# A change to a kernel

A Trainium2 kernel in Tile. Each change is traced through the code before it is run; then its result is given, and at the end why.

## The inputs

From the reference program:

~~~python
kernel_name = 'mk_prb_d1_jaxref_r8_c0c512'
~~~

The reference program's inputs, by name, type and shape:

~~~text
L0_attn_hidden_states: float32 [2, 512, 512]
L0_attn_qkv_w: float32 [12288, 512]
L0_attn_out_w: float32 [512, 4096]
L0_attn_gate_w: float32 [4096, 512]
L0_attn_norm_w: float32 [4096]
L0_ffn_W_base: float32 [512, 512]
L0_ffn_b_base: float32 [512]
L0_ffn_W_router: float32 [8, 512]
L0_ffn_A: float32 [8, 16, 512]
L0_ffn_B: float32 [8, 512, 16]
~~~

## The kernel

This version passes the check below.

~~~python
from collections import defaultdict
from contextlib import ExitStack
import numpy as np
import concourse.bass as bass
import concourse.tile as tile
from concourse import mybir
from concourse._compat import with_exitstack
from concourse.masks import make_identity
F32 = mybir.dt.float32
AF = mybir.ActivationFunctionType
ALU = mybir.AluOpType
AX = mybir.AxisListType
PSUM = bass.MemoryType.PSUM
DRAM = bass.MemoryType.DRAM
P = 128
B, S, HID = 2, 512, 512
H, D = 32, 128
KC = HID // P
TB = S // P
NT = B * TB
HG = 4
NG = H // HG
NP = H // 2
NE, R = 8, 16
ER = NE * R
SCALING = 32 / R
EPS = 1e-5
LOWEST = -3.0e38
SLOPE = (1 / 2 ** (8 / H)) ** (np.arange(H) + 1.0) * (1.0 - 1 / (32 - 1 + 1e-5) + 1e-5)
BLOCK_DECAY = [float(x) for x in np.exp(-SLOPE * P).astype(np.float32)]
@with_exitstack
def attn_moe_kernel(ctx: ExitStack, tc: tile.TileContext, x, qk_w, v_w, gate_w, out_w, norm_w,
                    decay, base_w, base_b, router_a_w, lora_b, out):
    nc = tc.nc
    dram = ctx.enter_context(tc.tile_pool(name="dram", bufs=1, space=DRAM))
    keep = ctx.enter_context(tc.tile_pool(name="keep", bufs=1))
    ps = ctx.enter_context(tc.tile_pool(name="ps", bufs=1, space=PSUM))
    attention = ctx.enter_context(ExitStack())
    work = attention.enter_context(tc.tile_pool(name="work", bufs=1))
    projections = ctx.enter_context(ExitStack())
    def right(name):
        return projections.enter_context(tc.tile_pool(name=name, bufs=1, side="right"))
    seeded = [ps.tile([P, 512], F32, tag=f"sd{i}", name=f"sd{i}") for i in range(3)]
    banks = {"fr": 2, "sc": 2, "at": 1}
    def bank(tag):
        return ps.tile([P, 512], F32, tag=tag, name=f"ps_{tag}", bufs=banks[tag])
    RING = {"qk": (2, 5), "v": (1, 5), "gate": (1, 3), "scores": (1, 3), "gT": (1, 2), "sq": (1, 1)}
    def ring(tag, shape=None):
        n, bufs = RING[tag]
        return work.tile(shape or [P, n * 512], F32, tag=tag, name=tag, bufs=bufs)
    def mm(o, lhsT, rhs, start, stop):
        nc.tensor.matmul(o, lhsT, rhs, start=start, stop=stop)
    ssq = [keep.tile([P, S], F32, tag=f"ssq{b}", name=f"ssq{b}") for b in range(B)]
    ident = keep.tile([P, P], F32, tag="ident", name="ident")
    ones = keep.tile([P, 1], F32, tag="ones", name="ones")
    nw = keep.tile([P, H], F32, tag="nw", name="nw")
    g_kept = [dram.tile([P, 2, 2, B, S // 2], F32, tag=f"g_kept{p}", name=f"g_kept{p}") for p in range(NP)]
    v_kept, gate_kept = ([dram.tile([P, 2, HG, B, S], F32, tag=f"{n}_kept{i}", name=f"{n}_kept{i}")
                          for i in range(NG // 2)] for n in ("v", "gate"))
    x_kept, x_base = (dram.tile([P, NT, HID], F32, tag=n, name=n) for n in ("x_kept", "x_base"))
    routed = dram.tile([P, NT, NE + ER], F32, tag="routed", name="routed")
    def inv_sqrt(sp, mean_sq, n, name, scale=None):
        a = sp.tile([P, n], F32, tag=f"{name}a", name=f"{name}a")
        y = sp.tile([P, n], F32, tag=f"{name}y", name=f"{name}y")
        z = sp.tile([P, n], F32, tag=f"{name}z", name=f"{name}z")
        if scale is None:
            nc.vector.tensor_scalar_add(a, mean_sq, EPS)
        else:
            nc.vector.tensor_scalar(a, mean_sq, scale, EPS, ALU.mult, ALU.add)
        nc.scalar.activation(z, a, AF.Sqrt)
        nc.vector.reciprocal(y, z)
        nc.vector.tensor_tensor(z, y, y, ALU.mult)
        nc.vector.tensor_tensor(z, z, a, ALU.mult)
        nc.vector.tensor_scalar(z, z, -0.5, 1.5, ALU.mult, ALU.add)
        nc.vector.tensor_tensor(y, y, z, ALU.mult)
        return y
    xs = right("xs")
    aw = right("aw")
    VG = 2 * (NG // 2)
    NSET = VG + NG
    blocks, sums2, operand = {}, {}, {}
    def kind(n):
        return 2 if n >= VG else n % 2
    def load_block(n, fo, ko):
        t = blocks[n, fo, ko] = aw.tile([P, 2, 2, 256], F32, tag="raw", name="raw", bufs=5)
        ks = slice(2 * ko, 2 * ko + 2)
        for i in range(2):
            if kind(n) == 0:
                nc.sync.dma_start(t[:, i], v_w[n - n % 2 + i][:, ks, fo * 256 : (fo + 1) * 256])
            elif kind(n) == 1:
                h = 4 * (n - n % 2) + 4 * i + 2 * fo
                nc.sync.dma_start(t[:, i], gate_w[h : h + 2, :, ks, :].rearrange("f p k d -> p f (k d)"))
            else:
                nc.sync.dma_start(t[:, :, i, :],
                                  qk_w[4 * (n - VG) + 2 * fo + i][:, :, ks, :].rearrange("p u k d -> p u (k d)"))
    def inner(n, block, fi, ki):
        x_, y_ = (ki, fi) if kind(n) == 0 else (fi, ki)
        return block[:, :, x_, y_ * P : (y_ + 1) * P]
    def encode(n, q):
        def outer(k, a, b, op):
            t = sums2[n, k] = aw.tile([P, 2, 2, 256], F32, tag="s", name="s", bufs=3)
            nc.gpsimd.tensor_tensor(t, a, b, op)
        b = {(i, j): blocks.get((n, i, j)) for i in range(2) for j in range(2)}
        if q == 6:
            outer(1, b[1, 0], b[1, 1], ALU.add)
            yield
            outer(2, sums2[n, 1], b[0, 0], ALU.subtract)
            yield
        elif q == 7:
            outer(3, b[0, 0], b[1, 0], ALU.subtract)
        elif q == 3:
            t = sums2[n, 4] = sums2[n, 2]
            nc.gpsimd.tensor_tensor(t, b[0, 1], t, ALU.subtract)
        for _ in range(1 if q == 6 else 3):
            yield
        block = {1: b[0, 0], 2: b[0, 1], 3: sums2.get((n, 4)), 4: b[1, 1], 5: sums2.get((n, 1)),
                 6: sums2.get((n, 2)), 7: sums2.get((n, 3))}[q]
        a11, a12, a21, a22 = (inner(n, block, i, j) for i in range(2) for j in range(2))
        e = aw.tile([P, 4, 2, P], F32, tag="e", name="e", bufs=3)
        nc.gpsimd.tensor_tensor(e[:, 0], a21, a22, ALU.add)
        yield
        nc.gpsimd.tensor_tensor(e[:, 1], e[:, 0], a11, ALU.subtract)
        yield
        nc.gpsimd.tensor_tensor(e[:, 2], a11, a21, ALU.subtract)
        yield
        nc.gpsimd.tensor_tensor(e[:, 3], a12, e[:, 1], ALU.subtract)
        operand[n, q] = {1: a11, 2: a12, 3: e[:, 3], 4: a22, 5: e[:, 0], 6: e[:, 1], 7: e[:, 2]}
    rounds = []
    for n in range(NSET):
        start = {0: [(0, 1), (1, 1), (0, 6)], 1: [(0, 4), (1, 6)]}.get(n, [(n, 1), (n - 1, 4), (n, 6)])
        rounds += start + [(n, q) for q in (2, 5, 7, 3)]
    rounds.append((NSET - 1, 4))
    xnT = xs.tile([P, KC, S], F32, tag="xnT", name="xnT")
    b22 = xs.tile([P, 2, S], F32, tag="b22", name="b22")
    xsum = [xs.tile([P, 2, S], F32, tag=f"xsum{i}", name=f"xsum{i}") for i in range(4)]
    xt = [xs.tile([P, 4, S // 2], F32, tag=f"xt{q}", name=f"xt{q}") for q in range(1, 8)]
    b11, b21 = xnT[:, 0:2], xnT[:, 2:4]
    b12 = ring("qk", [P, 2, S])
    with tc.tile_pool(name="setup", bufs=1, side="right") as sp:
        x_sb = [sp.tile([P, HID], F32, tag=f"x{t}", name=f"x{t}") for t in range(NT)]
        make_identity(nc, ident)
        nc.gpsimd.memset(ones, 1.0)
        wra = sp.tile([P, KC, NE + ER], F32, tag="wra", name="wra")
        wbase = sp.tile([P, KC, HID], F32, tag="wbase", name="wbase")
        for t in range(NT):
            nc.sync.dma_start(x_sb[t], x[t * P : (t + 1) * P, :])
            if t == 2:
                nc.sync.dma_start(wra, router_a_w)
        load_block(0, 0, 0)
        nc.sync.dma_start(wbase, base_w)
        for fo, ko in ((1, 0), (1, 1), (0, 1)):
            load_block(0, fo, ko)
        load_block(1, 0, 0)
        nc.sync.dma_start(nw, norm_w)
        for i in range(2):
            for _ in encode(*rounds[i]):
                pass
        nc.gpsimd.tensor_scalar(nw, nw, 0.5, None, ALU.mult)
        def tokens(t, c):
            b, tt = divmod(t, TB)
            of = slice(tt * P, (tt + 1) * P)
            return xnT[:, c, of] if b == 0 else b12[:, c, of] if c < 2 else b22[:, c - 2, of]
        ra_sb = sp.tile([P, NT, NE + ER], F32, tag="ra_sb", name="ra_sb")
        stats = sp.tile([P, NT, 6], F32, tag="stats", name="stats")
        mv = sp.tile([P, NT, 2], F32, tag="mv", name="mv")
        for g, ts in enumerate(((0,), (1, 2), (3, 4, 5), (6, 7))):
            for t in ts:
                nc.vector.bn_stats(stats[:, t, :], x_sb[t])
                nc.vector.bn_aggr(mv[:, t, :], stats[:, t, :])
            rstd = inv_sqrt(sp, mv[:, ts[0] : ts[-1] + 1, 1], len(ts), f"ln{g}")
            for i, t in enumerate(ts):
                b, tt = divmod(t, TB)
                of = slice(tt * P, (tt + 1) * P)
                xn = ring("gate")
                nc.vector.tensor_scalar(xn, x_sb[t], mv[:, t, 0:1], rstd[:, i : i + 1],
                                        ALU.subtract, ALU.mult)
                tp = bank("fr")
                for c in range(KC):
                    nc.tensor.transpose(tp[:, c * P : (c + 1) * P], xn[:, c * P : (c + 1) * P], ident)
                tp = tp.rearrange("p (c s) -> p c s", c=KC)
                if b == 0:
                    nc.scalar.copy(xnT[:, :, of], tp)
                else:
                    nc.scalar.copy(b12[:, :, of], tp[:, 0:2])
                    nc.scalar.copy(b22[:, :, of], tp[:, 2:4])
                ra = bank("sc")
                for c in range(KC):
                    mm(ra[:, : NE + ER], tokens(t, c), wra[:, c, :], c == 0, c == KC - 1)
                nc.scalar.copy(ra_sb[:, t, :], ra[:, : NE + ER])
        nc.sync.dma_start(routed, ra_sb)
        nc.vector.tensor_tensor(xsum[0], b12, b11, ALU.subtract)
        nc.vector.tensor_tensor(xsum[1], b22, xsum[0], ALU.subtract)
        nc.vector.tensor_tensor(xsum[2], b22, b12, ALU.subtract)
        nc.vector.tensor_tensor(xsum[3], b21, xsum[1], ALU.subtract)
        xo = dict(zip(range(1, 8), (b11, b21, b22, xsum[3], xsum[0], xsum[1], xsum[2])))
        HB = S // 2
        for q in (1, 6, 2, 5, 7, 3, 4):
            i11, i12, i21, i22 = (xo[q][:, c, j * HB : (j + 1) * HB] for c in range(2) for j in range(2))
            t = xt[q - 1]
            nc.vector.tensor_tensor(t[:, 0], i12, i11, ALU.subtract)
            nc.vector.tensor_tensor(t[:, 1], i22, t[:, 0], ALU.subtract)
            nc.vector.tensor_tensor(t[:, 2], i22, i12, ALU.subtract)
            nc.vector.tensor_tensor(t[:, 3], i21, t[:, 1], ALU.subtract)
        for t in range(NT):
            bp = seeded[t % 3]
            for c in range(KC):
                mm(bp, tokens(t, c), wbase[:, c, :], c == 0, c == KC - 1)
            o = ring("scores")
            nc.scalar.copy(o, bp)
            nc.sync.dma_start(x_base[:, t, :], o)
    aw2 = right("aw2")
    state_of = {}
    outer_sums = {}
    def temp(tag):
        return aw2.tile([P, 512], F32, tag=tag, name=tag, bufs=1 if tag.endswith("2") else 2)
    def inner_product(o, r, i, first):
        n, q = rounds[r]
        a = operand[n, q][i]
        x_ = {1: xo[q][:, 0, :HB], 2: xo[q][:, 1, :HB], 3: xo[q][:, 1, HB:], 4: xt[q - 1][:, 3],
              5: xt[q - 1][:, 0], 6: xt[q - 1][:, 1], 7: xt[q - 1][:, 2]}[i]
        for u in range(2):
            if kind(n) == 0:
                nc.tensor.matmul(o.rearrange("p (g j d) -> p j g d", g=2, j=2)[:, u], x_[:, u * P : (u + 1) * P],
                                 a, start=first and u == 0, stop=True, skip_group_check=True)
            else:
                nc.tensor.matmul(o[:, u * HB : (u + 1) * HB], a[:, u], x_, start=first and u == 0, stop=True,
                                 skip_group_check=True)
    ADDED = {1: [(None, "x1")], 6: [("x1", "u2")], 5: [("u2", "u4")], 7: [("u2", "u3"), ("u4", (1, 1))],
             2: [("x1", (0, 0))], 3: [("u4", (0, 1))], 4: [("u3", (1, 0))]}
    qk = {}
    def place(n, fo, to, ij):
        fi, ti = divmod(ij, 2)
        if kind(n) < 2:
            return ring("v")
        item = 4 * (n - VG) + 2 * fo + fi, to
        if item not in qk:
            qk[item] = ring("qk", [P, 2, S])
        return qk[item][:, :, ti * HB : (ti + 1) * HB]
    def result(n, fo, to, ij, v):
        fi, ti = divmod(ij, 2)
        if kind(n) == 1:
            nc.scalar.activation(v, v, AF.Tanh, scale=0.5)
        else:
            nc.scalar.activation(v, v, AF.Silu)
        if kind(n) < 2:
            kept = (v_kept, gate_kept)[kind(n)][n // 2]
            nc.sync.dma_start(kept[:, :, 2 * fo + fi, to, ti * HB : (ti + 1) * HB],
                              v.rearrange("p (u y) -> p u y", u=2))
        elif ij in (1, 2):
            complete((4 * (n - VG) + 2 * fo + fi, to))
    def after(r, i):
        n, q = rounds[r]
        st = state_of[r]
        adds = ADDED[q]
        def put(ij, v, more):
            for (_, to), t in zip(adds, more):
                new = isinstance(to, str)
                o = outer_sums[n, to][ij] if new else place(n, *to, ij)
                def halves(t):
                    return t.rearrange("p (u y) -> p u y", u=2) if len(o.shape) == 3 else t
                if t is None:
                    nc.scalar.copy(o, v)
                else:
                    nc.vector.tensor_tensor(o, halves(v), halves(t), ALU.add)
                if not new:
                    result(n, *to, ij, o)
        def addends(ij):
            return [outer_sums[n, src][ij] if src else None for src, _ in adds]
        def taken(tag, v, ij):
            got = []
            for j, t in enumerate(addends(ij)):
                o = temp(tag + "2" * j)
                if t is None:
                    nc.scalar.copy(o, v)
                else:
                    nc.vector.tensor_tensor(o, v, t, ALU.add)
                got.append(o)
            return got
        if i == 1:
            st["pb"] = seeded[0]
            nc.scalar.copy(st["pb"], st["pa"])
        elif i == 5:
            if len(adds) == 1:
                st["y"] = taken("y", st["pc"], 3)
            else:
                st["y"] = temp("y")
                nc.scalar.copy(st["y"], st["pc"])
        elif i == 2:
            put(0, st["pa"], addends(0))
        elif i == 6:
            st["pd"] = seeded[1 + r % 2]
            nc.scalar.copy(st["pd"], st["pb"])
            st["w"] = taken("w", st["pb"], 1)
        elif i == 3:
            put(1, st["pc"], st["w"])
        elif i == 7:
            if len(adds) == 1:
                put(3, st["pd"], st["y"])
            else:
                c = temp("w2")
                nc.vector.tensor_tensor(c, st["pd"], st["y"], ALU.add)
                put(3, c, addends(3))
        elif i == 4:
            put(2, st["pd"], addends(2))
    moe = {}
    def route():
        f = work.tile([P, 4, NT, NE], F32, tag="squares", name="squares", bufs=2)
        g = work.tile([P, 8, NT], F32, tag="kd", name="kd", bufs=2)
        lg, prio, hit1, hit2 = (f[:, i] for i in range(4))
        c1, m2, c2, w1, w2 = (g[:, i] for i in range(5))
        hl = moe["hl"] = ring("qk", [P, NT, NE, R])
        nc.sync.dma_start(lg, routed[:, :, :NE])
        nc.sync.dma_start(hl, routed[:, :, NE:].rearrange("p t (e r) -> p t e r", e=NE))
        for e in range(NE):
            nc.gpsimd.memset(prio[:, :, e : e + 1], float(NE - e))
        def wide(v):
            return v.unsqueeze(2).to_broadcast([P, NT, NE])
        def largest(m, c, hit):
            nc.vector.tensor_reduce(m, lg, AX.X, ALU.max)
            nc.vector.tensor_tensor(hit, lg, wide(m), ALU.is_equal)
            nc.vector.tensor_tensor(hit, hit, prio, ALU.mult)
            nc.vector.tensor_reduce(c, hit, AX.X, ALU.max)
            nc.vector.tensor_tensor(hit, hit, wide(c), ALU.is_equal)
        m1 = temp("w")[:, :NT]
        largest(m1, c1, hit1)
        nc.vector.scalar_tensor_tensor(lg, hit1, LOWEST, lg, ALU.mult, ALU.add)
        largest(m2, c2, hit2)
        nc.vector.tensor_tensor(w2, m1, m2, ALU.subtract)
        nc.scalar.activation(w2, w2, AF.Tanh, scale=0.5)
        nc.vector.tensor_scalar(w1, w2, SCALING / 2, SCALING / 2, ALU.mult, ALU.add)
        nc.vector.tensor_scalar(w2, w2, -SCALING / 2, SCALING / 2, ALU.mult, ALU.add)
        nc.vector.tensor_tensor(hit1, hit1, wide(w1), ALU.mult)
        nc.vector.tensor_tensor(hit2, hit2, wide(w2), ALU.mult)
        nc.vector.tensor_tensor(hit1, hit1, hit2, ALU.add)
        hl = hl.rearrange("p t e r -> p (t e) r")
        nc.vector.tensor_tensor(hl, hl, hit1.rearrange("p t e -> p (t e)").unsqueeze(2).to_broadcast([P, NT * NE, R]),
                                ALU.mult)
    def transpose_experts():
        hT = moe["hT"] = ring("qk", [P, NT, P])
        moe["wlb"], moe["bias"] = ring("scores"), ring("scores")
        nc.sync.dma_start(moe["wlb"], lora_b)
        nc.sync.dma_start(moe["bias"], base_b.partition_broadcast(P))
        for q in range(2):
            tp = bank("at")
            for i in range(4):
                nc.tensor.transpose(tp[:, i * P : (i + 1) * P],
                                    moe["hl"][:, q * 4 + i].rearrange("p e r -> p (e r)"), ident)
            nc.scalar.copy(hT[:, 4 * q : 4 * q + 4, :], tp.rearrange("p (t n) -> p t n", t=4))
    def experts(t):
        o, x_ = ring("gate"), ring("gate")
        nc.sync.dma_start(o, x_base[:, t, :])
        nc.sync.dma_start(x_, x[t * P : (t + 1) * P, :])
        nc.gpsimd.tensor_tensor(o, o, moe["bias"], ALU.add)
        nc.gpsimd.tensor_tensor(o, o, x_, ALU.add)
        lp = bank("at")
        mm(lp, moe["hT"][:, t, :], moe["wlb"], True, True)
        nc.vector.tensor_tensor(o, o, lp, ALU.add)
        nc.sync.dma_start(x_kept[:, t, :], o)
    later = defaultdict(list)
    ready = {}
    items = []
    now = [0]
    seen = set()
    def complete(item):
        items.append(item)
        g = running[len(items) - 1] = attend(*item)
        ready[len(items) - 1] = now[0] + 4
        later[now[0] + 2].append(g)
        later[now[0] + 6].append(g)
    def attend(head, b):
        s_, u, f = head // 8, head // HG % 2, head % HG
        q, k = qk[head, b][:, 0], qk.pop((head, b))[:, 1]
        squares = work.tile([P, 4, TB - 1, 32], F32, tag="squares", name="squares", bufs=2)
        nc.vector.transpose(squares.rearrange("p c j d -> p j c d"), k[:, : (TB - 1) * P])
        kept = dram.tile([P, 4, TB - 1, 32], F32, tag="k_kept", name="k_kept", bufs=3)
        nc.sync.dma_start(kept, squares)
        mask = work.tile([P, 2, P], F32, tag="mask", name="mask", bufs=3)
        nc.sync.dma_start(mask[:, 0, :], decay[head][:, :P])
        nc.sync.dma_start(mask[:, 1, :], decay[head][P - 1, P : 2 * P].partition_broadcast(P))
        yield
        kt = work.tile([P, 4, TB - 1, 32], F32, tag="kt", name="kt", bufs=2)
        for c in range(4):
            nc.sync.dma_start(kt[32 * c : 32 * c + 32], kept[:, c].rearrange("(a i) j d -> i a j d", a=4))
        v = ring("v")
        nc.sync.dma_start(v, v_kept[s_][:, u, f, b, :])
        yield
        pc = bank("sc")
        for j in range(TB):
            mm(pc[:, j * P : (j + 1) * P], k[:, j * P : (j + 1) * P], q[:, j * P : (j + 1) * P], True, True)
        sc = ring("scores", [P, TB, P])
        nc.vector.tensor_tensor(sc, pc.rearrange("p (j n) -> p j n", j=TB),
                                mask[:, 0, :].unsqueeze(1).to_broadcast([P, TB, P]), ALU.mult)
        qd = work.tile([P, TB - 1, P], F32, tag="qd", name="qd", bufs=3)
        nc.gpsimd.tensor_tensor(qd, q[:, P:].rearrange("p (j n) -> p j n", j=TB - 1),
                                mask[:, 1, :].unsqueeze(1).to_broadcast([P, TB - 1, P]), ALU.mult)
        gate = ring("gate")
        nc.sync.dma_start(gate, gate_kept[s_][:, u, f, b, :])
        yield
        kd = work.tile([P, TB - 1, P], F32, tag="kd", name="kd", bufs=2)
        nc.scalar.activation(kd.rearrange("p j (a d) -> p a j d", a=4), kt, AF.Copy,
                             scale=mask[:, 0, P - 1 : P])
        yield
        pu = bank("sc")
        for j in range(TB - 1):
            mm(pu[:, j * P : (j + 1) * P], kd[:, j, :], v[:, j * P : (j + 1) * P], True, True)
        state = work.tile([P, TB - 1, D], F32, tag="state", name="state", bufs=2)
        nc.vector.tensor_copy(state[:, 0, :], pu[:, :P])
        for j in range(1, TB - 1):
            nc.vector.scalar_tensor_tensor(state[:, j, :], state[:, j - 1, :], BLOCK_DECAY[head],
                                           pu[:, j * P : (j + 1) * P], ALU.mult, ALU.add)
        yield
        pa = bank("at")
        for j in range(TB):
            o = pa[:, j * P : (j + 1) * P]
            mm(o, v[:, j * P : (j + 1) * P], sc[:, j, :], True, j == 0)
            if j:
                mm(o, state[:, j - 1, :], qd[:, j - 1, :], False, True)
        if b not in seen:
            seen.add(b)
            nc.scalar.activation(ssq[b], pa, AF.Square)
        else:
            sq = ring("sq")
            nc.scalar.activation(sq, pa, AF.Square)
            nc.gpsimd.tensor_tensor(ssq[b], ssq[b], sq, ALU.add)
        gT = ring("gT")
        nc.vector.scalar_tensor_tensor(gT, gate, 1.0, pa, ALU.add, ALU.mult)
        nc.sync.dma_start(g_kept[head // 2][:, :, head % 2, b, :], gT.rearrange("p (f s) -> p f s", f=2))
        yield
    running = {}
    ITEMS = H * B
    def stages():
        for i in range(ITEMS + 2):
            if i < ITEMS:
                while i not in ready or ready[i] > now[0]:
                    yield None
                next(running[i])
            if 1 <= i <= ITEMS:
                next(running[i - 1])
            if i < ITEMS:
                yield True
            if 1 <= i <= ITEMS:
                next(running[i - 1])
                yield True
            if i >= 2:
                next(running[i - 2])
                yield True
    stage = stages()
    SLOTS = ((0, 1), (0, 5), (0, 2), (1, 7), (0, 6), (0, 3), (1, 4))
    credit = 0.0
    in_order = ctx.enter_context(ExitStack())
    for k in range(7 * len(rounds) + 7):
        now[0] = k
        r0, m = divmod(k, 7)
        if m == 0:
            if r0 < len(rounds) and rounds[r0] == (VG, 1):
                in_order.enter_context(tc.manual_schedule(engines={
                    mybir.EngineType.PE, mybir.EngineType.Activation, mybir.EngineType.DVE, mybir.EngineType.Pool}))
            if r0 == 2:
                route()
            if r0 == 5:
                transpose_experts()
            if r0 in range(8, 8 + 3 * NT, 3):
                experts((r0 - 8) // 3)
            if r0 + 2 < len(rounds):
                coming = encode(*rounds[r0 + 2])
            if r0 < len(rounds):
                n, q = rounds[r0]
                state_of[r0] = {}
                for _, to in ADDED[q]:
                    if to == "u3":
                        outer_sums[n, to] = outer_sums[n, "u2"]
                    elif isinstance(to, str):
                        if (n, q) == (1, 1):
                            t = [ring("qk", [P, 2, 512]) for _ in range(2)]
                            outer_sums[n, to] = [t[ij // 2][:, ij % 2] for ij in range(4)]
                        else:
                            t = aw2.tile([P, 4, 512], F32, tag="sum", name="sum", bufs=3)
                            outer_sums[n, to] = [t[:, ij] for ij in range(4)]
                if n + 1 < NSET:
                    for fo, ko in {5: ((0, 0),), 7: ((1, 0), (1, 1)), 3: ((0, 1),)}.get(q, ()):
                        if (n + 1, fo, ko) not in blocks:
                            load_block(n + 1, fo, ko)
        for g in later.pop(k, ()):
            next(g)
        if r0 + 2 < len(rounds):
            next(coming, None)
        back, i = SLOTS[m]
        r = r0 - back
        if 0 <= r < len(rounds):
            st = state_of[r]
            if i in (1, 5):
                st["pa" if i == 1 else "pc"] = bank("fr" if kind(rounds[r][0]) == 2 or i == 1 else "sc")
            inner_product(st[{1: "pa", 2: "pa", 5: "pc", 3: "pc", 6: "pb", 7: "pd", 4: "pd"}[i]], r, i, i in (1, 5))
            after(r, i)
        if items:
            credit = min(credit + 24 / 49, 1.5)
            if credit >= 1 and next(stage):
                credit -= 1
    projections.close()
    HT, HO = S // 2, HID // 2
    gated_pool = right("gated_pool")
    w_o, gated, gsum, wsum = {}, {}, {}, {}
    FIRST, LAST = (1, 6, 5, 7), (2, 3, 4)
    def load_out_w(p):
        g, h = divmod(2 * p, HG)
        w = gated_pool.tile([P, 2, HID], F32, tag=f"wo{p}", name="wo")
        nc.sync.dma_start(w, out_w[g][:, h : h + 2, :])
        for j in range(2):
            nc.scalar.activation(w[:, j, :], w[:, j, :], AF.Copy, scale=nw[:, 2 * p + j : 2 * p + j + 1])
        w_o[p] = w
    def load_gated(f, p):
        gated[f, p] = gated_pool.tile([P, 2, B, HT], F32, tag="gated", name="gated", bufs=4)
        nc.sync.dma_start(gated[f, p], g_kept[p][:, f])
    def operands(f, p):
        a = gated[f, p]
        s = gsum[f, p] = gated_pool.tile([P, 4, HT], F32, tag="gsum", name="gsum", bufs=3)
        nc.vector.tensor_tensor(s[:, 0], a[:, 0, 1], a[:, 1, 1], ALU.add)
        nc.vector.tensor_tensor(s[:, 1], s[:, 0], a[:, 0, 0], ALU.subtract)
        nc.vector.tensor_tensor(s[:, 2], a[:, 0, 0], a[:, 0, 1], ALU.subtract)
        nc.vector.tensor_tensor(s[:, 3], a[:, 1, 0], s[:, 1], ALU.subtract)
        w = w_o[p]
        b11, b12, b21, b22 = w[:, 0, :HO], w[:, 0, HO:], w[:, 1, :HO], w[:, 1, HO:]
        t = wsum[f, p] = gated_pool.tile([P, 4, HO], F32, tag="wsum", name="wsum", bufs=3)
        nc.gpsimd.tensor_tensor(t[:, 0], b12, b11, ALU.subtract)
        nc.gpsimd.tensor_tensor(t[:, 1], b22, t[:, 0], ALU.subtract)
        nc.gpsimd.tensor_tensor(t[:, 2], b22, b12, ALU.subtract)
        nc.gpsimd.tensor_tensor(t[:, 3], b21, t[:, 1], ALU.subtract)
    def out_product(f, p, n, sums):
        a, s, w, t = gated[f, p], gsum[f, p], w_o[p], wsum[f, p]
        l, r = {1: (a[:, 0, 0], w[:, 0, :HO]), 2: (a[:, 1, 0], w[:, 1, :HO]), 3: (s[:, 3], w[:, 1, HO:]),
                4: (a[:, 1, 1], t[:, 3]), 5: (s[:, 0], t[:, 0]), 6: (s[:, 1], t[:, 1]),
                7: (s[:, 2], t[:, 2])}[n]
        for i in range(2):
            nc.tensor.matmul(sums[n][:, i * HO : (i + 1) * HO], l[:, i * P : (i + 1) * P], r,
                             start=p == 0 and i == 0, stop=p == NP - 1, skip_group_check=True)
    EARLY = 3
    sums = [{}, {}]
    early = iter([(i, n) for i in range(EARLY) for n in FIRST])
    for k in sorted(later):
        for g in later[k]:
            next(g)
    now[0] += 4
    for i in range(EARLY):
        load_gated(0, i)
        load_out_w(i)
    load_out_w(EARLY)
    left = 0
    while True:
        s_ = next(stage, "end")
        if s_ == "end":
            break
        if s_:
            left += 1
            if left == 3:
                sums[0].update({1: bank("fr"), 6: bank("fr"), 5: seeded[0], 7: seeded[1]})
                for i in range(EARLY):
                    operands(0, i)
            if left >= 5:
                for e in [next(early, None)]:
                    if e:
                        out_product(0, *e, sums[0])
    for e in early:
        out_product(0, *e, sums[0])
    in_order.close()
    attention.close()
    late = ctx.enter_context(tc.tile_pool(name="late", bufs=1))
    pr = bank("at")
    sums[0][2], sums[0][3], sums[0][4] = bank("sc"), bank("sc"), seeded[2]
    load_gated(0, EARLY)
    load_out_w(EARLY + 1)
    for i in range(EARLY):
        for n in LAST:
            out_product(0, i, n, sums[0])
        if i == 0:
            rms = []
            for b in range(B):
                for tt in range(TB):
                    mm(pr[:, b * TB + tt : b * TB + tt + 1], ssq[b][:, tt * P : (tt + 1) * P], ones, True, True)
            rms = inv_sqrt(late, pr[:, : B * TB], B * TB, "rms", 1.0 / (H * D))
    x_back = late.tile([P, NT, HID], F32, tag="x_back", name="x_back")
    todo = [(0, p) for p in range(EARLY, NP)] + [(1, p) for p in range(NP)]
    HELD = 3
    def finish(f, n, b, half, u, v):
        y = late.tile([P, 2, HO], F32, tag=f"y{n}", name=f"y{n}")
        for i in range(2):
            t = b * TB + 2 * f + i
            nc.vector.scalar_tensor_tensor(y[:, i], u[:, i * HO : (i + 1) * HO], rms[:, t : t + 1],
                                           x_back[:, t, half * HO : (half + 1) * HO], ALU.mult, ALU.add)
        for i in range(2):
            t = b * TB + 2 * f + i
            nc.vector.scalar_tensor_tensor(y[:, i], v[:, i * HO : (i + 1) * HO], rms[:, t : t + 1],
                                           y[:, i], ALU.mult, ALU.add)
            nc.sync.dma_start(out[t * P : (t + 1) * P, half * HO : (half + 1) * HO], y[:, i])
    def whole(n):
        return late.tile([P, 2 * HO], F32, tag=n, name=n)
    def first_results(f):
        m = sums[f]
        p1, p5, u2, u3, u4 = (whole(n) for n in ("p1", "p5", "u2", "u3", "u4"))
        nc.scalar.copy(p1, m[1])
        nc.vector.tensor_tensor(u2, m[6], p1, ALU.add)
        nc.scalar.copy(p5, m[5])
        nc.vector.tensor_tensor(u3, m[7], u2, ALU.add)
        nc.vector.tensor_tensor(u4, u2, p5, ALU.add)
        return p1, p5, u3, u4
    for i, (f, p) in enumerate(todo):
        if i + 1 < len(todo):
            load_gated(*todo[i + 1])
        if f == 0:
            if p + 2 < NP:
                load_out_w(p + 2)
            if p == NP // 2:
                nc.sync.dma_start(x_back, x_kept)
        if (f, p) == (1, 0):
            sums[1][1] = bank("at")
            sums[1][6], sums[1][5], sums[1][7], sums[1][4] = bank("fr"), bank("fr"), seeded[0], seeded[1]
            sums[1][2], sums[1][3] = bank("sc"), bank("sc")
        operands(f, p)
        for n in FIRST + (LAST if f == 0 or p < NP - HELD else ()):
            out_product(f, p, n, sums[f])
        if (f, p) == (0, NP - 1):
            p1, p5, u3, u4 = first_results(0)
            finish(0, 1, 0, 0, p1, sums[0][2])
            finish(0, 2, 0, 1, u4, sums[0][3])
            finish(0, 3, 1, 0, u3, sums[0][4])
            finish(0, 4, 1, 1, u3, p5)
    for n in LAST:
        for p in range(NP - HELD, NP):
            out_product(1, p, n, sums[1])
        if n == 2:
            p1, p5, u3, u4 = first_results(1)
            finish(1, 4, 1, 1, u3, p5)
            finish(1, 1, 0, 0, p1, sums[1][2])
        else:
            finish(1, n, *((0, 1, u4) if n == 3 else (1, 0, u3)), sums[1][n])
def _decay():
    base = 1.0 / 2.0 ** (8.0 / H)
    slope = base ** (np.arange(H) + 1.0) * (1.0 - 1 / (32 - 1 + 1e-5) + 1e-5)
    dist = np.arange(S)[None, :] - np.arange(P)[:, None]
    table = np.where(dist >= 0, np.exp(-slope[:, None, None] * np.maximum(dist, 0)), 0.0)
    return table.astype(np.float32)
def _chunked(w):
    return w.reshape(w.shape[0], KC, P).transpose(2, 1, 0)
def kernel(**inputs):
    import concourse.bacc as bacc
    from concourse.bass_utils import run_bass_kernel_spmd
    a = {n.removeprefix("L0_"): np.asarray(v) for n, v in inputs.items()}
    qkv = a["attn_qkv_w"].reshape(H, 3, D, KC, P)
    router_a = np.concatenate([a["ffn_W_router"], a["ffn_A"].reshape(ER, HID)], axis=0)
    laid = {
        "x": a["attn_hidden_states"].reshape(B * S, HID),
        "qk_w": qkv[:, :2].transpose(0, 4, 1, 3, 2),
        "v_w": qkv[:, 2].reshape(NG, HG, D, KC, P).transpose(0, 4, 3, 1, 2).reshape(NG, P, KC, HG * D),
        "gate_w": a["attn_gate_w"].reshape(H, D, KC, P).transpose(0, 3, 2, 1),
        "out_w": a["attn_out_w"].reshape(HID, NG, HG, D).transpose(1, 3, 2, 0),
        "norm_w": a["attn_norm_w"].reshape(H, D).transpose(1, 0),
        "decay": _decay(),
        "base_w": _chunked(a["ffn_W_base"]),
        "base_b": a["ffn_b_base"],
        "router_a_w": _chunked(router_a),
        "lora_b": a["ffn_B"].transpose(0, 2, 1).reshape(ER, HID),
    }
    nc = bacc.Bacc("TRN2", target_bir_lowering=False, num_devices=1)
    arrays, args = {}, []
    for name, v in laid.items():
        v = np.ascontiguousarray(v)
        arrays[f"in_{name}"] = v
        args.append(nc.dram_tensor(f"in_{name}", v.shape, mybir.dt.from_np(v.dtype), kind="ExternalInput").ap())
    args.append(nc.dram_tensor("out_0", (B * S, HID), F32, kind="ExternalOutput").ap())
    with tile.TileContext(nc) as tc:
        attn_moe_kernel(tc, *args)
    r = run_bass_kernel_spmd(nc, [arrays], core_ids=[0])
    return r.results[0]["out_0"].reshape(B, S, HID)
~~~

## The check

Each version is built for the chip and then run in the instruction-level simulator with its race detector on. The run must end, and the outputs must be finite and agree with the reference within bounds. A version can fail by a data race, a semaphore race, a deadlock, NaN or inf, wrong values, a read of memory that it has not written, or a refusal by the build. The simulator fills memory that was never written with NaN and refuses most reads of bytes that still belong to an earlier tile. Tile gives a tile its slot at its first write; tiles of one tag take their slots in the order in which the code first writes them, while other ready work may be reordered; a deadlock over slots is found when the kernel is built.

## Change 1, to the kernel above

~~~diff
--- before.py
+++ after.py
@@ -365,13 +365,14 @@
         items.append(item)
         g = running[len(items) - 1] = attend(*item)
         ready[len(items) - 1] = now[0] + 4
-        later[now[0] + 2].append(g)
-        later[now[0] + 6].append(g)
+        for slots in (2, 3, 6):
+            later[now[0] + slots].append(g)
     def attend(head, b):
         s_, u, f = head // 8, head // HG % 2, head % HG
         q, k = qk[head, b][:, 0], qk.pop((head, b))[:, 1]
         squares = work.tile([P, 4, TB - 1, 32], F32, tag="squares", name="squares", bufs=2)
         nc.vector.transpose(squares.rearrange("p c j d -> p j c d"), k[:, : (TB - 1) * P])
+        yield
         kept = dram.tile([P, 4, TB - 1, 32], F32, tag="k_kept", name="k_kept", bufs=3)
         nc.sync.dma_start(kept, squares)
         mask = work.tile([P, 2, P], F32, tag="mask", name="mask", bufs=3)
@@ -424,6 +425,7 @@
             nc.gpsimd.tensor_tensor(ssq[b], ssq[b], sq, ALU.add)
         gT = ring("gT")
         nc.vector.scalar_tensor_tensor(gT, gate, 1.0, pa, ALU.add, ALU.mult)
+        yield
         nc.sync.dma_start(g_kept[head // 2][:, :, head % 2, b, :], gT.rearrange("p (f s) -> p f s", f=2))
         yield
     running = {}
@@ -443,6 +445,7 @@
                 yield True
             if i >= 2:
                 next(running[i - 2])
+                later[now[0] + 2].append(running[i - 2])
                 yield True
     stage = stages()
     SLOTS = ((0, 1), (0, 5), (0, 2), (1, 7), (0, 6), (0, 3), (1, 4))
@@ -453,8 +456,8 @@
         r0, m = divmod(k, 7)
         if m == 0:
             if r0 < len(rounds) and rounds[r0] == (VG, 1):
-                in_order.enter_context(tc.manual_schedule(engines={
-                    mybir.EngineType.PE, mybir.EngineType.Activation, mybir.EngineType.DVE, mybir.EngineType.Pool}))
+                in_order.enter_context(tc.manual_schedule(engines={getattr(mybir.EngineType, e) for e in (
+                    "PE", "Activation", "DVE", "Pool", "SP")}))
             if r0 == 2:
                 route()
             if r0 == 5:
@@ -482,8 +485,6 @@
                             load_block(n + 1, fo, ko)
         for g in later.pop(k, ()):
             next(g)
-        if r0 + 2 < len(rounds):
-            next(coming, None)
         back, i = SLOTS[m]
         r = r0 - back
         if 0 <= r < len(rounds):
@@ -492,6 +493,8 @@
                 st["pa" if i == 1 else "pc"] = bank("fr" if kind(rounds[r][0]) == 2 or i == 1 else "sc")
             inner_product(st[{1: "pa", 2: "pa", 5: "pc", 3: "pc", 6: "pb", 7: "pd", 4: "pd"}[i]], r, i, i in (1, 5))
             after(r, i)
+        if r0 + 2 < len(rounds):
+            next(coming, None)
         if items:
             credit = min(credit + 24 / 49, 1.5)
             if credit >= 1 and next(stage):
@@ -536,29 +539,30 @@
     EARLY = 3
     sums = [{}, {}]
     early = iter([(i, n) for i in range(EARLY) for n in FIRST])
-    for k in sorted(later):
-        for g in later[k]:
-            next(g)
+    def pass_on():
+        for k in sorted(later):
+            for g in later.pop(k):
+                next(g)
+    pass_on()
     now[0] += 4
     for i in range(EARLY):
         load_gated(0, i)
         load_out_w(i)
     load_out_w(EARLY)
     left = 0
-    while True:
-        s_ = next(stage, "end")
-        if s_ == "end":
-            break
-        if s_:
-            left += 1
-            if left == 3:
-                sums[0].update({1: bank("fr"), 6: bank("fr"), 5: seeded[0], 7: seeded[1]})
-                for i in range(EARLY):
-                    operands(0, i)
-            if left >= 5:
-                for e in [next(early, None)]:
-                    if e:
-                        out_product(0, *e, sums[0])
+    for s_ in stage:
+        left += 1
+        if left == 5:
+            sums[0].update({1: bank("fr"), 6: bank("fr"), 5: seeded[0], 7: seeded[1]})
+        if 5 <= left < 5 + EARLY:
+            operands(0, left - 5)
+        if left >= 7:
+            for e in [next(early, None), next(early, None)]:
+                if e:
+                    out_product(0, *e, sums[0])
+        if left > 1:
+            pass_on()
+    pass_on()
     for e in early:
         out_product(0, *e, sums[0])
     in_order.close()
~~~

### Trace

1. The hunks in order.
 - `complete` queues three `later` calls, at now+2, +3 and +6, where it queued two. `attend` gains a yield after `nc.vector.transpose` (tag squares) and another between the gT write and its `g_kept` store.
 - `stages` queues `later[now+2]` for `running[i-2]`.
 - `manual_schedule` gains SP, so every `nc.sync.dma_start` from round (8,1) to `in_order.close()` is issued in program order.
 - `next(coming, None)` moves behind `inner_product` and `after`. This touches tags e and s.
 - The tail gets `pass_on`, a `for s_ in stage` loop, one `operands` call per step, and two early products per step.

2. Do the yields and calls agree? The yields in `attend` now come after transpose, mask, v, gate, kd, state, gT and store: 8. The calls are three from `complete`, four from `stages` and one from the new append, also 8. No StopIteration arises, and every store is traced by the last `pass_on()`. `ready` (now+4) precedes the +6 call, so a stage call may run the kt section and the +6 call the scores. Each generator still keeps its own section order, so this is harmless.

3. Can `pass_on` or the new loop go wrong? `sorted(later)` is a list and `later.pop(k)` removes a key once; no `attend` section appends to `later`. After `now[0] += 4` every item is ready, so `stage` never yields None and `left` counts true steps. `sums[0]` is set at left 5, operands run at 5, 6 and 7, and products start at 7. The first two products are for i=0, whose operands exist. With two per step, i=1 comes at left 9 and i=2 at 11, also after their operands.

4. Is the moved `next(coming)` safe for tag e (bufs 3)? e of round r+2 is first written at the fourth call, m=3 of round r. e of round r-1 is last read by i=7 at m=3 of round r, and that product now stands before the write. Seven calls still finish the operand, two rounds before its use. For s (bufs 3), s1 and s3 of a set are free by round (n+1,1), where two are written. That closes as well.

5. SP in order: could raw (bufs 5) stall it? At round (n,3), b11 of n, b00', b10' and b11' are live, and b01 of n was last read in round 5. The load of b01' is the fifth live tile and takes a free slot. There is no stall that needs later work.

6. Next is kt (bufs 2). It is written at the v/kt section and read by the Activation instruction `nc.scalar.activation(kd..., kt, ...)`, which is stage call #2, made at the stage start of the following item. Completion times within a set, in slots from (n,1): an item ends at m=5 of its round or m=6 of the next. For n=15 the positions are 1:0, (14,4):1, 6:2, 2:3, 5:4, 7:5, 3:6, (15,4):7. The last items are item 58 at 40, 59 at 47, 60 at 48, 61 at 54 (q4, fi 0), 62 at 55 (q3, fi 1) and 63 at 62, which is the last k of the main loop.

7. Stage starts: item 59 cannot start before 47+4=51. Steps cost one credit at 24/49 a slot, about one per 2 slots, and three steps lie between starts. Starting at 51 with 0.5 credit left, steps fall at 53 and 55, then item 60 starts at 57, steps follow at 59 and 61, and item 61 would start at 63. The main loop ends at 62, so items 61, 62 and 63 start in the tail. Hence kd of 60, 61 and 62 are all traced in the tail.

8. kt writes: item 60 at 48+6=54, item 61 at 54+6=60, item 62 at 55+6=61, and item 63 in the first `pass_on()`. At slot 61, kt of 60 and 61 hold both slots, neither having been read. The DMA for kt of item 62 must wait until kd of item 60 has run on Activation, and that instruction stands later in the program.

9. Does Activation reach kd of item 60 without SP? Between them the program has:
 `for i in range(EARLY): load_gated(0, i); load_out_w(i)` and `load_out_w(EARLY)`.
 `load_out_w` issues `nc.sync.dma_start(w, out_w...)` and then `nc.scalar.activation(w[:, j, :], ..., AF.Copy, scale=nw...)`. Both stand before the stage loop. `in_order` is still open, so Activation runs in program order and the wo scaling must precede kd of item 60. The scaling needs the wo DMA. With SP now in order, the wo DMA stands behind kt of item 62.

10. This gives a cycle: kt(62) on SP waits for a kt slot, the slot waits for kd(60) on Activation, kd(60) stands behind the wo scaling, the scaling waits for the wo DMA, and that DMA stands behind kt(62) on SP. Before the change SP lay outside the manual engine set, so the scheduler could place the wo DMAs ahead of the blocked kt.

11. Could an off-by-one in step 7 dissolve it? If item 61 started by 62, kd(60) would be in the main loop and kt(62) would pass. kt(63), in `pass_on`, would still be third beside kt(61) and kt(62), because kd(61) waits for the start of item 62, six slots later. The same cycle forms with kt(63). The mask ring (bufs 3) shows it again: masks of 60, 61 and 62 are held when mask 63 is loaded, and their last reads are the same kd instructions.

12. Remaining rings. Gate (bufs 3) is loaded at a stage start, and its third-back tile is read by #4 before that, so it closes. v (bufs 5) holds items 59 to 63 at most when v of 63 is traced. Item 58's #4 falls at slot 61, inside the main loop, so v adds nothing. gT (bufs 2) is stored two slots after its write, before the next gT. These stay sound.

13. Weighing: the generator counts, the e/s/raw tags and the early products hold. The fault is the in-order SP queue holding a third live kt load ahead of the wo loads that Activation needs before it can free a kt slot. It depends on program order rather than timing, so it should appear on every schedule, most likely as a slot deadlock found by the build.

Verdict before the run: it deadlocks (chance of passing: 7 in 100).

### Result

The version deadlocked.

~~~text
DeadlockException: Deadlock detected!
Tile kt_8030 (needed by I-8031, InstDMACopy from kernel.py::384) is waiting for a slot of tag 'kt' (without tag= or offset=, a tile's tag is its name) of pool 'work' (bufs=2); all of that tag's slots are held by kt_7954, kt_8023.
If the tiles on a line above must be live at the same time, raise bufs= for their tag or give some of them another tag.
  line 673, in kernel: with tile.TileContext(nc) as tc:
~~~

## Trying a fix

Step 10 found it: counted by step 8's slots, `kt_8030` is likely item 62, with `kt_7954` and `kt_8023` items 60 and 61. A repair must put the `wo` scaling behind kd(60) and, for item 63, kd(61); two more kt slots would leave mask stuck.

~~~diff
--- before.py
+++ after.py
@@ -509,6 +509,4 @@
         w = gated_pool.tile([P, 2, HID], F32, tag=f"wo{p}", name="wo")
         nc.sync.dma_start(w, out_w[g][:, h : h + 2, :])
-        for j in range(2):
-            nc.scalar.activation(w[:, j, :], w[:, j, :], AF.Copy, scale=nw[:, 2 * p + j : 2 * p + j + 1])
         w_o[p] = w
     def load_gated(f, p):
@@ -523,4 +521,7 @@
         nc.vector.tensor_tensor(s[:, 3], a[:, 1, 0], s[:, 1], ALU.subtract)
         w = w_o[p]
+        if f == 0:
+            for j in range(2):
+                nc.scalar.activation(w[:, j, :], w[:, j, :], AF.Copy, scale=nw[:, 2 * p + j : 2 * p + j + 1])
         b11, b12, b21, b22 = w[:, 0, :HO], w[:, 0, HO:], w[:, 1, :HO], w[:, 1, HO:]
         t = wsum[f, p] = gated_pool.tile([P, 4, HO], F32, tag="wsum", name="wsum", bufs=3)
~~~

Scaling now starts at `left == 5`, after kd(60) and kd(61), so kt and mask of item 63 get slots and SP reaches the `wo` loads. Each `operands(0, p)` runs once and before every product of p, so each weight is scaled exactly once. No tile is added. The risk is a different count of stage steps in the tail, or a fault that the deadlock hid; recounting gate, gT and v found no further cycle. Chance of passing: 80 in 100.

The patched version passed the check.

The run confirms that moving the scaling into `operands` cures the deadlock; the patched version was not run on a chip. SP stays in the ordered set. The patch moves the scaling of every weight from its load to `operands(0, p)`, so the four weights that were scaled before the stage steps no longer are. "A repair must put the `wo` scaling behind kd(60)" is too strong: ending the manual order before the tail would also free Activation. No run tried more kt slots or each hunk alone.

## Why change 1 failed

The rule comes from the code: under `manual_schedule` each engine in the set issues in program order. A load that waits for a ring slot therefore holds back every later load on SP, and the read that frees the slot must not stand behind work that needs one of those later loads.

Before the change SP was outside the set, so the `wo` loads could be issued ahead of the waiting kt load, and Activation, still in program order, could finish the scaling and reach kd(60).

On a chip. The build stops while the instructions are being ordered, so no program exists and nothing reaches a chip.

The trace in hindsight. The verdict was right. Steps 6 to 10 decided it: the completion slots, the start of item 61 after slot 62, and the wo load between kt(62) and kd(60).

In step 12, "Gate (bufs 3) is loaded at a stage start" does not hold for every item. An item that starts before its +6 call runs the kt section at the stage start, as step 2 says, and loads its gate in the +6 call: item 59 does so at slots 51 and 53. The gate of item 56 has been read by then, so the conclusion about the ring stands.

The blocked tag alone does not settle step 11's doubt about an off-by-one, since kt(63) would block on the same tag. The ids seven apart do, by inference: a kt section makes the kt tile, four kt loads, the v tile and the v load, and slot 60 has no product and, by step 7, no stage step. The next kt section is then that of slot 61, item 62.

The mask variant in step 11 was not reached. The patched version keeps the mask and kt rings and the in-order SP queue, and passes.

To carry over. When the DMA queue joins an in-order schedule, check, above all at the hand-over to a tail phase, whether a load waiting for a ring slot stands ahead of a load that an in-order engine needs before it reaches the read that frees the slot.
